# A change to a kernel

A Trainium2 kernel in Tile. Each change is traced through the code before it is run; then its result is given, and at the end why.

## The inputs

From the reference program:

~~~python
kernel_name = 'mk_cond_seq_d2_seqx_r2_03b7c5'
~~~

The reference program's inputs, by name, type and shape:

~~~text
x: float32 [32, 128, 512]
cond_1024: float32 [32, 512]
mask_BxS_bf0: bool [32, 128]
L0_cond_W_ada: float32 [512, 512]
L0_cond_b_ada: float32 [512]
L0_cond_ln1_g: float32 [512]
L0_cond_ln1_b: float32 [512]
L0_cond_Wqkv: float32 [3072, 512]
L0_cond_qn_g: float32 [64]
L0_cond_qn_b: float32 [64]
L0_cond_kn_g: float32 [64]
L0_cond_kn_b: float32 [64]
L0_cond_Wout: float32 [512, 1024]
L0_cond_mlp_g: float32 [512]
L0_cond_mlp_b: float32 [512]
L0_cond_Wgate: float32 [8, 512]
L0_cond_fc1s: float32 [8, 2048, 512]
L0_cond_b1s: float32 [8, 2048]
L0_cond_fc2s: float32 [8, 512, 2048]
L0_cond_b2s: float32 [8, 512]
L1_cond_w_adaln1: float32 [1024, 512]
L1_cond_b_adaln1: float32 [1024]
L1_cond_w_adaln2: float32 [1024, 512]
L1_cond_b_adaln2: float32 [1024]
L1_cond_wq: float32 [512, 512]
L1_cond_bq: float32 [512]
L1_cond_wk: float32 [512, 512]
L1_cond_bk: float32 [512]
L1_cond_wv: float32 [512, 512]
L1_cond_bv: float32 [512]
L1_cond_wo: float32 [512, 512]
L1_cond_bo: float32 [512]
L1_cond_w1: float32 [2048, 512]
L1_cond_b1: float32 [2048]
L1_cond_w2: float32 [512, 2048]
L1_cond_b2: float32 [512]
~~~

## The kernel

This version passes the check below. Parts that the changes do not touch are left out, as marked.

~~~python
import math
from contextlib import ExitStack
import concourse.bass as bass
import concourse.tile as tile
from concourse import mybir
from concourse.masks import make_identity
from concourse._compat import with_exitstack
F32 = mybir.dt.float32
BF16 = mybir.dt.bfloat16
I32 = mybir.dt.int32
U8 = mybir.dt.uint8
AF = mybir.ActivationFunctionType
ALU = mybir.AluOpType
AX = mybir.AxisListType
PSUM = bass.MemoryType.PSUM
DRAM = bass.MemoryType.DRAM
P = 128
S = 128
D = 512
DC = D // P
H0, HD0 = 16, 64
H1, HD1 = 16, 32
E, DD = 8, 2048
MLP = 2048
EPS = 1e-5
# ... lines 26 to 35 left out
PE, DVE, ACT, POOL, SP = "PE", "DVE", "ACT", "POOL", "SP"
ENGINES = (PE, DVE, ACT, POOL, SP)
class Buf:
    __slots__ = ("cls", "shape", "dtype", "name", "tile", "left", "end", "writers", "readers")
    def __init__(self, cls, shape, dtype, name, tile=None):
        self.cls, self.shape, self.dtype, self.name, self.tile = cls, shape, dtype, name, tile
        self.left, self.end = 0, 0.0
        self.writers, self.readers = {}, {}
    @property
    def t(self):
        if self.tile is None:
            self.tile = self.cls.pool.tile(self.shape, self.dtype, tag=self.cls.name, name=self.name)
        return self.tile
class Slots:
    def __init__(self, pool, name, n):
        self.pool, self.name = pool, name
        self.free = [0.0] * n
class Op:
    __slots__ = ("alts", "prio", "job", "keep", "deps", "n", "ready", "next", "bufs", "lat", "done", "table", "seq")
class Sched:
    WAIT = {PE: 0.30, DVE: 0.16, ACT: 0.16, POOL: 0.25, SP: 0.1}
    def __init__(self, window):
        self.ops, self.window = [], window
    def op(self, eng, us, fn, w=(), r=(), prio=0.0, job=0, keep=0, lat=0.0, table=None, also=()):
        o = Op()
        o.alts = {eng: (us, fn)}
        for e, u, f in also:
            o.alts[e] = (u, f)
        o.prio, o.job, o.keep, o.lat, o.table = prio, job, keep, lat, table
        o.deps, o.next, o.ready, o.done, o.seq = set(), [], 0.0, False, len(self.ops)
        o.bufs = []
        for accesses, writes in ((r, False), (w, True)):
            for a in accesses:
                b, part = a if isinstance(a, tuple) else (a, None)
                if b not in o.bufs:
                    o.bufs.append(b)
                if part is None:
                    hit = [x for s in b.writers.values() for x in s]
                    if writes:
                        hit += [x for s in b.readers.values() for x in s]
                else:
                    hit = b.writers.get(part, []) + b.writers.get(None, [])
                    if writes:
                        hit = hit + b.readers.get(part, []) + b.readers.get(None, [])
                o.deps.update(hit)
                if writes:
                    if part is None:
                        b.writers, b.readers = {None: [o]}, {}
                    else:
                        b.writers[part] = [o]
                        b.readers[part] = []
                else:
                    b.readers.setdefault(part, []).append(o)
        o.deps.discard(o)
        for b in o.bufs:
            b.left += 1
        o.n = len(o.deps)
        for d in o.deps:
            d.next.append(o)
        self.ops.append(o)
        return o
    def run(self):
# ... lines 98 to 107 left out
        table = None
        live = set()
# ... lines 110 to 133 left out
        while left:
            best = None
            for e in ENGINES:
# ... lines 137 to 139 left out
                for o in cand[e]:
# ... lines 141 to 144 left out
                    us = o.alts[e][0]
# ... lines 146 to 151 left out
                if pick is not None:
                    _, o, at, us = pick
# ... lines 154 to 159 left out
            _, e, o, at, us = best
            for a in o.alts:
                cand[a].remove(o)
            for b in o.bufs:
                if b.cls is not None and b.tile is None:
                    b.cls.free.sort()
                    k = max(i for i, f in enumerate(b.cls.free) if f <= at)
                    b.cls.free.pop(k)
                    b.t
            o.alts[e][1]()
            o.done = True
            left -= 1
            end = at + us
            plan.append((e, at, us, o.prio))
            free[e] = end
            if e == ACT and o.table is not None:
                table = o.table
            for b in o.bufs:
                b.left -= 1
                b.end = max(b.end, end + o.lat)
                if b.left == 0 and b.cls is not None:
                    b.cls.free.append(b.end + 0.2)
            for x in o.next:
                x.n -= 1
                wait = 0.0 if (len(x.alts) == 1 and e in x.alts and not o.lat) else self.WAIT[e]
                x.ready = max(x.ready, end + o.lat + wait)
                if x.n == 0 and x.job in live:
                    offer(x)
            jobs[o.job] -= 1
            while front < len(order) and jobs[order[front]] == 0:
                front += 1
# ... lines 191 to 206 stand in the diff
        for g in list(active):
            if next(g, "end") == "end":
                active.remove(g)
@with_exitstack
def tile_kernel(ctx: ExitStack, tc: tile.TileContext, x, condT, mask, cols, w_ada, wqkv, wout, wgate,
                fc1, fc2, b2s, w_adaln1, w_adaln2, wq, wk, wv, wo, w1, w2, bo, b2, out):
    nc = tc.nc
    NB = x.shape[0]
    NT = NB * S
    KCAP = NT // E
    NH = KCAP // P
    GW = D + E
    const = ctx.enter_context(tc.tile_pool(name="const", bufs=1))
    dram = ctx.enter_context(tc.tile_pool(name="dram", bufs=1, space=DRAM))
    wpool = ctx.enter_context(tc.tile_pool(name="wpool", bufs=12))
    tok = dram.tile([NT, GW], F32, name="tok")
    acc = dram.tile([NT, D], F32, name="acc")
    def load_w(src, k0, n0, name):
        t = wpool.tile([P, 4, 512], F32, tag="w", name=name)
        nc.sync.dma_start(
            t, src[k0 : k0 + 512, n0 : n0 + 512].rearrange("(k p) n -> p k n", p=P)
        )
        return t
    ident = const.tile([P, P], F32, name="ident")
    make_identity(nc, ident)
    ones = const.tile([P, P], BF16, name="ones")
# ... lines 233 to 248 left out
    def col(name, i=0):
        return prm[:, COL[name] + i : COL[name] + i + 1]
    cT = const.tile([P, DC, NB], F32, name="cT")
    nc.sync.dma_start(cT, condT.rearrange("(k p) b -> p k b", p=P))
    wada_t = load_w(w_ada, 0, 0, "wada")
    wg = const.tile([P, DC, E], F32, name="wg")
    nc.sync.dma_start(wg, wgate.rearrange("(k p) e -> p k e", p=P))
    hshift = const.tile([P, DC, NB], F32, name="hshift")
    ss1 = const.tile([P, 8, NB], F32, name="ss1")
    ss2 = const.tile([P, 8, NB], F32, name="ss2")
    g_all = const.tile([P, NB, E], F32, name="g_all")
    idx = const.tile([P, E, NH], I32, name="idx")
    def rsqrt(pool, v, tag):
        shape = list(v.shape)
        y = pool.tile(shape, F32, tag=tag + "y", name=tag + "y")
        t = pool.tile(shape, F32, tag=tag + "t", name=tag + "t")
        nc.vector.tensor_scalar(y.bitcast(I32), v.bitcast(I32), -0.5, float(0x5F3759DF), ALU.mult, ALU.add)
        for _ in range(4):
            nc.vector.scalar_tensor_tensor(t, y, -0.5, y, ALU.mult, ALU.mult)
            nc.vector.tensor_tensor(t, t, v, ALU.mult)
            nc.vector.scalar_tensor_tensor(y, t, 1.5, y, ALU.add, ALU.mult)
        return y
    def layernorm(pool, src, dst):
        st = pool.tile([P, 6], F32, tag="ln_st", name="ln_st")
        nc.vector.bn_stats(st, src)
        mv = pool.tile([P, 2], F32, tag="ln_mv", name="ln_mv")
        nc.vector.bn_aggr(mv, st)
        v = pool.tile([P, 1], F32, tag="ln_v", name="ln_v")
        nc.vector.tensor_scalar(v, mv[:, 1:2], EPS, None, ALU.add)
        r = rsqrt(pool, v, "ln_")
        nc.vector.tensor_scalar(dst, src, mv[:, 0:1], r, ALU.subtract, ALU.mult)
    def transpose4(dst, src):
        for c in range(4):
            nc.tensor.transpose(dst[:, c * P : (c + 1) * P], src[:, c * P : (c + 1) * P], ident)
# ... lines 283 to 432 stand in the diff
    def load_expert(e):
        f1, f2 = [], []
        for j in range(4):
            f1.append(load_w(fc1[e], 0, j * 512, f"fc1_{e}_{j}"))
            f2.append(load_w(fc2[e], j * 512, 0, f"fc2_{e}_{j}"))
        ew[e] = (f1, f2)
    load_expert(0)
    with ExitStack() as rt:
        rp = rt.enter_context(tc.tile_pool(name="route", bufs=1))
        r2 = rt.enter_context(tc.tile_pool(name="route2", bufs=2))
        ps_r = rt.enter_context(tc.tile_pool(name="routeps", bufs=2, space=PSUM))
        ps_a = rt.enter_context(tc.tile_pool(name="adaps", bufs=2, space=PSUM))
        def adaln():
            for n, (ss, nm) in enumerate(((ss1, "b_adaln1"), (ss2, "b_adaln2"))):
                for c in range(8):
                    pa = ps_a.tile([P, 512], F32, tag="pa", name=f"pad_{n}_{c}")
                    for k in range(DC):
                        nc.tensor.matmul(pa[:, :NB], wad_t[2 * n + c // 4][:, k, (c % 4) * P : (c % 4 + 1) * P],
                                         cT[:, k, :], start=(k == 0), stop=(k == DC - 1))
                    nc.vector.tensor_scalar(ss[:, c, :], pa[:, :NB], col(nm, c), 1.0 if c < 4 else 0.0,
                                            ALU.add, ALU.add)
        adaln()
        def per_expert(a):
            return a.unsqueeze(1).to_broadcast([P, NB, E])
        def count(m, name):
            c = r2.tile([P, E], BF16, tag="cnt", name=name)
            with nc.allow_low_precision(reason="whole numbers up to 32"):
                nc.vector.tensor_reduce(c, m.rearrange("p b e -> p e b"), AX.X, ALU.add)
            pc = ps_r.tile([P, 512], F32, tag="pr", name=name + "p")
# ... lines 462 to 465 left out
        for bit in range(29, -1, -1):
            cand = r2.tile([P, E], I32, tag="cand", name=f"cand_{bit}")
            nc.vector.tensor_scalar(cand, thr, 1 << bit, None, ALU.bitwise_or)
            ge = r2.tile([P, NB, E], BF16, tag="cmp", name=f"cmp_{bit}")
            nc.vector.tensor_tensor(ge, g_all, per_expert(cand.bitcast(F32)), ALU.is_ge)
            pc = count(ge, f"cn_{bit}")
            keep = r2.tile([P, E], I32, tag="keep", name=f"keep_{bit}")
# ... lines 473 to 475 left out
        def prefix(m, name):
# ... lines 477 to 485 left out
            pp = ps_r.tile([P, 512], F32, tag="pr", name=name + "p")
            pv = pp[:, : NB * E]
# ... lines 488 to 496 left out
        first = rp.tile([P, NB, E], BF16, name="first")
# ... lines 498 to 521 left out
        for e in range(E):
            oh = r2.tile([P, NB, P], BF16, tag="oh", name=f"oh_{e}")
# ... lines 524 to 527 left out
            pi = ps_r.tile([P, 512], F32, tag="pr", name=f"pi_{e}")
# ... lines 529 to 531 left out
            pv = pi[:, : NH * 2].rearrange("p (h two) -> p h two", two=2)
            row = r2.tile([P, NH], F32, tag="row", name=f"row_{e}")
# ... lines 534 to 536 left out
    with ExitStack() as mo:
        ep = mo.enter_context(tc.tile_pool(name="moe", bufs=2))
        gp = mo.enter_context(tc.tile_pool(name="moeg", bufs=2 * NH))
        sml = mo.enter_context(tc.tile_pool(name="moesml", bufs=4))
        ps_acc = mo.enter_context(tc.tile_pool(name="moeacc", bufs=1, space=PSUM))
        ps_h = mo.enter_context(tc.tile_pool(name="moeh", bufs=2, space=PSUM))
        ps_tr = mo.enter_context(tc.tile_pool(name="moetr", bufs=2, space=PSUM))
# ... lines 544 to 553 left out
        def normed(e):
            gT = ep.tile([P, DC, KCAP], F32, tag="gT", name=f"gT_{e}")
            gTs[e] = gT
            for h in range(NH):
                xn = ep.tile([P, D], F32, tag="xn", name=f"xn_{e}_{h}")
                layernorm(sml, xgs[e][h][:, :D], xn)
                tp = ps_tr.tile([P, 512], F32, tag="tr", name=f"tpg_{e}_{h}")
                transpose4(tp, xn)
                for c in range(DC):
                    nc.vector.tensor_scalar(gT[:, c, h * P : (h + 1) * P], tp[:, c * P : (c + 1) * P],
                                            col("mlp_g", c), col("mlp_b", c), ALU.mult, ALU.add)
                yield
        def expert(e):
# ... lines 567 to 582 left out
            for c in range(NC):
# ... lines 584 to 588 left out
                                     start=(c == 0), stop=(c == NC - 1))
                yield
            for h in range(NH):
                y = ep.tile([P, D], F32, tag="y", name=f"y_{e}_{h}", bufs=4)
                nc.vector.tensor_tensor(y, ya[h], b2t, ALU.add)
                nc.vector.tensor_scalar(y, y, xgs[e][h][:, D + e : D + e + 1], None, ALU.mult)
                nc.gpsimd.indirect_dma_start(
                    out=acc[:, :], out_offset=bass.IndirectOffsetOnAxis(ap=idx[:, e, h : h + 1], axis=0),
                    in_=y, in_offset=None, compute_op=ALU.add,
                )
        gather(0)
        run_all(normed(0))
        for e in range(E):
            if e + 1 < E:
                load_expert(e + 1)
                gather(e + 1)
            else:
                l1w["q"], l1w["k"], l1w["v"], l1w["o"] = (
                    load_w(w, 0, 0, f"w{n}") for n, w in (("q", wq), ("k", wk), ("v", wv), ("o", wo))
                )
                l1w["1"] = [load_w(w1, 0, j * 512, f"w1_{j}") for j in range(4)]
                l1w["2"] = [load_w(w2, j * 512, 0, f"w2_{j}") for j in range(4)]
            run_all(expert(e), normed(e + 1) if e + 1 < E else None)
    GB = 2
    NG = NB // GB
# ... lines 614 to 639 stand in the diff
        nc.sync.dma_start(b2_t, b2.partition_broadcast(P))
        mk = cp.tile([P, NT // 4], I32, name="mk")
        nc.sync.dma_start(mk, mask.partition_broadcast(P))
        mk8 = mk.bitcast(U8)
        z = cp.tile([P, NB], F32, name="z")
        nc.vector.tensor_reduce(z, mk8.rearrange("p (b s) -> p b s", s=S), AX.X, ALU.add)
        nc.vector.tensor_scalar(z, z, -1.0, float(S), ALU.mult, ALU.add)
        nc.vector.tensor_scalar(z, z, 1.0, None, ALU.min)
        zr = cp.tile([P, NB], F32, name="zr")
        nc.vector.reciprocal(zr, z)
        nc.vector.tensor_tensor(z, z, zr, ALU.mult)
        bvb = cp.tile([P, DC, P], F32, name="bvb")
        for c in range(DC):
            nc.vector.tensor_copy(bvb[:, c, :], col("bv", c).to_broadcast([P, P]))
        pb0 = psp.tile([P, D], F32, tag="ps", name="pb0")
        for c in range(DC):
# ... lines 656 to 687 stand in the diff
                    xn.t, s.t, mv.t[:, 2 * i : 2 * i + 1], y.t[:, i : i + 1], ALU.subtract, ALU.mult),
                    w=[xn], r=[s, mv, y], prio=pr, job=job)
                sch.op(PE, 4 * TR, lambda tp=tp, xn=xn: transpose4(tp.t, xn.t), w=[tp], r=[xn], prio=pr, job=job)
                for c in range(DC):
                    def ev(e, tp=tp, c=c, i=i):
                        o_, x_ = dst[c // 2].t[:, c % 2, (off + i) * S : (off + i + 1) * S], tp.t[:, c * P : (c + 1) * P]
                        b = b0 + off + i
                        sc_, sh_ = ss[:, c, b : b + 1], ss[:, 4 + c, b : b + 1]
                        if e == DVE:
                            nc.vector.tensor_scalar(o_, x_, sc_, sh_, ALU.mult, ALU.add)
                        else:
                            nc.scalar.activation(o_, x_, AF.Identity, bias=sh_, scale=sc_)
                    sch.op(DVE, dve_us(P, 2), lambda ev=ev: ev(DVE), also=[(ACT, act_us(P, 2), lambda ev=ev: ev(ACT))],
                           w=[(dst[c // 2], (c % 2, off + i))], r=[tp], prio=pr, job=job)
        def group(g):
            b0 = g * GB
            pr = g * 1000.0
            x2 = [row(f"x2_{g}_{i}") for i in range(GB)]
            for i in range(GB):
                sch.op(SP, 0.06, lambda i=i: nc.sync.dma_start(x2[i].t, acc[(b0 + i) * S : (b0 + i + 1) * S, :]),
                       w=[x2[i]], lat=3.0, prio=pr, job=g)
            nT = [row(f"nT_{g}_{j}", (P, 2, GT)) for j in range(2)]
            norm_T(x2, nT, ss1, b0, f"a1_{g}", pr - 820, g)
            qT = [row(f"qT_{g}_{j}", (P, 2, GT)) for j in range(2)]
            kT = [row(f"kT_{g}_{j}", (P, 2, GT)) for j in range(2)]
            for dst, w_, bn in ((qT, "q", "bq"), (kT, "k", "bk")):
                for c in range(DC):
                    pq = bank(f"p{w_}_{g}_{c}", (P, GT))
# ... lines 716 to 720 left out
                    sch.op(DVE, dve_us(GT, 1), lambda pq=pq, dst=dst, bn=bn, c=c: nc.vector.tensor_scalar(
                        dst[c // 2].t[:, c % 2, :], pq.t, col(bn, c), None, ALU.add),
                        also=[(ACT, act_us(GT, 1), lambda pq=pq, dst=dst, bn=bn, c=c: nc.scalar.activation(
# ... lines 724 to 726 left out
            for i in range(GB):
                pv = bank(f"pv_{g}_{i}")
# ... lines 729 to 733 left out
                sch.op(ACT, act_us(D), lambda pv=pv, i=i: nc.scalar.copy(v[i].t, pv.t),
                       also=[(DVE, dve_us(D), lambda pv=pv, i=i: nc.vector.tensor_copy(v[i].t, pv.t))],
                       w=[v[i]], r=[pv], prio=pr - 820 + 10, job=g)
            sm_scale = 1.0 / math.sqrt(HD1)
            x3 = [row(f"x3_{g}_{i}") for i in range(GB)]
            for i in range(GB):
                b = b0 + i
                pa = pr + 100 + 30 * i
# ... lines 742 to 747 left out
                po = bank(f"po_{g}_{i}")
                rsum = sml(f"rsum_{g}_{i}", H1)
                scs = [bank(f"sc_{g}_{i}_{r}", (P, 4, S)) for r in range(4)]
                for t in range(4):
                    def quad(t=t, scs=scs, bs=bs):
                        for r in range(4):
                            rs = slice(r * 32, r * 32 + 32)
# ... lines 755 to 757 left out
                for r in range(4):
                    sm, nm, pe = row(f"sm_{g}_{i}_{r}", (P, 4, S)), sml(f"nm_{g}_{i}_{r}", 4), row(f"pe_{g}_{i}_{r}", (P, 4, S))
# ... lines 760 to 766 left out
                    for t in range(4):
                        h = 4 * t + r
                        sch.op(ACT, 0.5, lambda sm=sm, nm=nm, pe=pe, t=t, h=h, rsum=rsum: nc.scalar.activation(
                            pe.t[:, t, :], sm.t[:, t, :], AF.Exp, bias=nm.t[:, t : t + 1], scale=sm_scale,
                            accum_out=rsum.t[:, h : h + 1]),
# ... lines 772 to 779 left out
                    def pv4(pT=pT, po=po, i=i, r=r):
                        for t in range(4):
                            h = 4 * t + r
                            nc.tensor.matmul(po.t[:, h * HD1 : (h + 1) * HD1], pT.t[:, t, :],
                                             v[i].t[:, h * HD1 : (h + 1) * HD1], start=True, stop=True)
# ... lines 785 to 895 left out
~~~

## The check

Each version is built for the chip and then run in the instruction-level simulator with its race detector on. The run must end, and the outputs must be finite and agree with the reference within bounds. A version can fail by a data race, a semaphore race, a deadlock, NaN or inf, wrong values, a read of memory that it has not written, or a refusal by the build. The simulator fills memory that was never written with NaN and refuses most reads of bytes that still belong to an earlier tile. Tile gives a tile its slot at its first write; tiles of one tag take their slots in the order in which the code first writes them, while other ready work may be reordered; a deadlock over slots is found when the kernel is built.

## Change 1, to the kernel above

~~~diff
--- before.py
+++ after.py
@@ -191,16 +191,62 @@
             if front < len(order):
                 admit()
         return plan
-def interleave(gens, lag):
-    waiting, active, since = list(gens), [], lag
-    while waiting or active:
-        if waiting and (not active or since >= lag):
-            active.append(waiting.pop(0))
-            since = 0
-        for g in list(active):
-            if next(g, "end") == "end":
-                active.remove(g)
-        since += 1
+def mm_us(n, count=1):
+    return count * 2 * max(2 * n / 2400 + 0.0025, 0.11)
+TR = 0.11
+def dve_us(n, ptrs=0, half=False):
+    return 0.15 + n / (1920 if half else 960) + 0.06 * ptrs
+def act_us(n, ptrs=0):
+    return 0.19 + n / 1200 + 0.093 * ptrs
+def pool_us(n):
+    return 0.2 + n / 550
+class Stage:
+    def __init__(self, nc, ctx, tc, name, window, rows=44, smls=24):
+        self.nc, self.sch = nc, Sched(window=window)
+        rowp = ctx.enter_context(tc.tile_pool(name=name + "rows", bufs=rows))
+        smlp = ctx.enter_context(tc.tile_pool(name=name + "sml", bufs=smls))
+        self.psp = ctx.enter_context(tc.tile_pool(name=name + "ps", bufs=8, space=PSUM))
+        self.rows, self.smls, self.banks = Slots(rowp, "row", rows), Slots(smlp, "sml", smls), Slots(self.psp, "ps", 8)
+    def row(self, name, shape=(P, D)):
+        return Buf(self.rows, list(shape), F32, name)
+    def sml(self, name, n):
+        return Buf(self.smls, [P, n], F32, name)
+    def bank(self, name, shape=(P, D)):
+        return Buf(self.banks, list(shape), F32, name)
+    def stands(self, t):
+        return Buf(None, None, None, None, tile=t)
+    def newton(self, v, n, name, pr, job):
+        nc, sch = self.nc, self.sch
+        y, t = self.sml(name + "y", n), self.sml(name + "t", n)
+        us = dve_us(n)
+        sch.op(DVE, us, lambda: nc.vector.tensor_scalar(
+            y.t.bitcast(I32), v.t.bitcast(I32), -0.5, float(0x5F3759DF), ALU.mult, ALU.add),
+            w=[y], r=[v], prio=pr, job=job)
+        for _ in range(3):
+            sch.op(DVE, us, lambda: nc.vector.scalar_tensor_tensor(t.t, y.t, -0.5, y.t, ALU.mult, ALU.mult),
+                   w=[t], r=[y], prio=pr, job=job)
+            sch.op(DVE, us, lambda: nc.vector.tensor_tensor(t.t, t.t, v.t, ALU.mult),
+                   w=[t], r=[t, v], prio=pr, job=job)
+            sch.op(DVE, us, lambda: nc.vector.scalar_tensor_tensor(y.t, t.t, 1.5, y.t, ALU.add, ALU.mult),
+                   w=[y], r=[t, y], prio=pr, job=job)
+        return y
+    def normed(self, srcs, name, pr, job):
+        nc, sch, n = self.nc, self.sch, len(srcs)
+        mv, v = self.sml(name + "mv", 2 * n), self.sml(name + "v", n)
+        for i, s in enumerate(srcs):
+            st = self.sml(f"{name}st{i}", 6)
+            sch.op(DVE, dve_us(D), lambda st=st, s=s: nc.vector.bn_stats(st.t, s.t), w=[st], r=[s], prio=pr, job=job)
+            sch.op(DVE, 0.17, lambda st=st, i=i: nc.vector.bn_aggr(mv.t[:, 2 * i : 2 * i + 2], st.t),
+                   w=[(mv, i)], r=[st], prio=pr, job=job)
+        sch.op(DVE, 0.15, lambda: nc.vector.tensor_scalar(
+            v.t, mv.t.rearrange("p (n two) -> p n two", two=2)[:, :, 1], EPS, None, ALU.add),
+            w=[v], r=[mv], prio=pr, job=job)
+        return mv, self.newton(v, n, name, pr, job)
+    def copy(self, out, src, n, dst, pr, job, part=None, first=ACT):
+        nc = self.nc
+        ways = {ACT: (ACT, act_us(n), lambda: nc.scalar.copy(out(), src())),
+                DVE: (DVE, dve_us(n), lambda: nc.vector.tensor_copy(out(), src()))}
+        return ways[first], [ways[ACT if first == DVE else DVE]]
 def run_all(*gens):
     active = [g for g in gens if g is not None]
     while active:
@@ -283,150 +329,213 @@
     def bcast(a, n):
         return a.unsqueeze(2).to_broadcast([a.shape[0], a.shape[1], n])
     with ExitStack() as l0:
-        xpool = l0.enter_context(tc.tile_pool(name="xpool", bufs=4))
-        xts = {}
+        st = Stage(nc, l0, tc, "l0", window=3, rows=46, smls=40)
+        sch, row, sml, bank, stands = st.sch, st.row, st.sml, st.bank, st.stands
+        sm_scale = 1.0 / math.sqrt(HD0)
+        wqkv_t, wout_t = {}, {}
+        wq_b = {}
+        x_b = {}
         def load_x(b):
-            if b < NB:
-                xts[b] = xpool.tile([P, D], F32, tag="x", name=f"x_{b}")
-                nc.sync.dma_start(xts[b], x[b])
+            x_b[b] = row(f"x_{b}")
+            sch.op(SP, 0.06, lambda b=b: nc.sync.dma_start(x_b[b].t, x[b]), w=[x_b[b]], lat=3.0, prio=b * 100 - 190,
+                   job=b // 2)
         load_x(0)
         load_x(1)
-        wqkv_t = [load_w(wqkv, 0, j * 512, f"wqkv_{j}") for j in range(6)]
-        wout_t = [load_w(wout, k * 512, 0, f"wout_{k}") for k in range(2)]
-        big = l0.enter_context(tc.tile_pool(name="l0big", bufs=2))
-        mid = l0.enter_context(tc.tile_pool(name="l0mid", bufs=3))
-        sml = l0.enter_context(tc.tile_pool(name="l0sml", bufs=4))
-        ps_mm = l0.enter_context(tc.tile_pool(name="l0mm", bufs=2, space=PSUM))
-        ps_sc = l0.enter_context(tc.tile_pool(name="l0sc", bufs=2, space=PSUM))
-        ps_tr = l0.enter_context(tc.tile_pool(name="l0tr", bufs=2, space=PSUM))
-        ps_o = l0.enter_context(tc.tile_pool(name="l0o", bufs=2, space=PSUM))
-        sT = sml.tile([P, DC, NB], F32, tag="sT", name="sT", bufs=1)
-        nc.scalar.activation(sT, cT, AF.Silu)
+        hs_b = stands(hshift)
+        for i, j in enumerate((4, 5, 0, 1, 2, 3)):
+            wqkv_t[j] = wpool.tile([P, 4, 512], F32, tag="w", name=f"wqkv_{j}")
+            wq_b[j] = stands(wqkv_t[j])
+            sch.op(SP, 0.06, lambda j=j: nc.sync.dma_start(
+                wqkv_t[j], wqkv[0:512, j * 512 : (j + 1) * 512].rearrange("(k p) n -> p k n", p=P)),
+                w=[wq_b[j]], lat=6.0 + 5.0 * i, prio=-180, job=0)
+        wo_b = []
+        for k in range(2):
+            wout_t[k] = wpool.tile([P, 4, 512], F32, tag="w", name=f"wout_{k}")
+            wo_b.append(stands(wout_t[k]))
+            sch.op(SP, 0.06, lambda k=k: nc.sync.dma_start(
+                wout_t[k], wout[k * 512 : (k + 1) * 512, :].rearrange("(k p) n -> p k n", p=P)),
+                w=[wo_b[k]], lat=40.0, prio=-170, job=0)
+        for j in range(4):
+            wm = sml(f"wm_{j}", 32)
+            wv_ = wqkv_t[j].rearrange("p k (h d) -> p (k h) d", d=HD0)
+            sch.op(DVE, 2.3, lambda wm=wm, wv_=wv_: nc.vector.tensor_reduce(wm.t, wv_, AX.X, ALU.add),
+                   w=[wm], r=[wq_b[j]], prio=-100, job=0)
+            sch.op(DVE, 0.2, lambda wm=wm: nc.vector.tensor_scalar(wm.t, wm.t, 1.0 / HD0, None, ALU.mult),
+                   w=[wm], r=[wm], prio=-100, job=0)
+            sch.op(DVE, 2.3, lambda wm=wm, wv_=wv_: nc.vector.tensor_tensor(wv_, wv_, bcast(wm.t, HD0), ALU.subtract),
+                   w=[wq_b[j]], r=[wq_b[j], wm], prio=-100, job=0)
+        sT = row("sT", (P, DC, NB))
+        sch.op(ACT, 0.5, lambda: nc.scalar.activation(sT.t, cT, AF.Silu), w=[sT], prio=-120, job=0, table="silu")
+        ada_b = stands(wada_t)
+        sch.op(SP, 0.01, lambda: None, w=[ada_b], lat=9.0, prio=-300, job=0)
         for c in range(DC):
-            pa = ps_tr.tile([P, 512], F32, tag="tr", name=f"pa_{c}")
-            for k in range(DC):
-                nc.tensor.matmul(pa[:, :NB], wada_t[:, k, c * P : (c + 1) * P], sT[:, k, :],
-                                 start=(k == 0), stop=(k == DC - 1))
-            nc.vector.tensor_scalar(hshift[:, c, :], pa[:, :NB], col("b_ada", c), col("ln1_b", c), ALU.add, ALU.add)
-        def l0_batch(b):
-            load_x(b + 2)
-            xt = xts[b]
-            xn = mid.tile([P, D], F32, tag="xn", name=f"xn_{b}", bufs=2)
-            layernorm(sml, xt, xn)
-            tp = ps_tr.tile([P, 512], F32, tag="tr", name=f"tpx_{b}")
-            transpose4(tp, xn)
-            hT = mid.tile([P, DC, S], F32, tag="hT", name=f"hT_{b}", bufs=2)
+            pa = bank(f"pa_{c}")
+            def ada(pa=pa, c=c):
+                for k in range(DC):
+                    nc.tensor.matmul(pa.t[:, :NB], wada_t[:, k, c * P : (c + 1) * P], sT.t[:, k, :],
+                                     start=(k == 0), stop=(k == DC - 1))
+            sch.op(PE, mm_us(NB, DC), ada, w=[pa], r=[sT, ada_b], prio=-110, job=0)
+            sch.op(DVE, 0.25, lambda pa=pa, c=c: nc.vector.tensor_scalar(
+                hshift[:, c, :], pa.t[:, :NB], col("b_ada", c), col("ln1_b", c), ALU.add, ALU.add),
+                w=[(hs_b, c)], r=[pa], prio=-110, job=0)
+        def pair(g):
+            job, b0 = g, 2 * g
+            prn = b0 * 100 - 130
+            if g:
+                load_x(b0)
+                load_x(b0 + 1)
+            xs = [x_b[b0], x_b[b0 + 1]]
+            mv, y = st.normed(xs, f"n1_{g}", prn, job)
+            lg = sml(f"lg_{g}", 2 * E)
+            for i in range(2):
+                batch(b0 + i, i, job, mv, y, lg)
+            pg = b0 * 100 + 150
+            gm, gs = sml(f"gm_{g}", 2), sml(f"gs_{g}", 2)
+            lv = lambda a: a.rearrange("p (n e) -> p n e", e=E)
+            sch.op(DVE, 0.17, lambda: nc.vector.tensor_reduce(gm.t, lv(lg.t), AX.X, ALU.max), w=[gm], r=[lg], prio=pg, job=job)
+            sch.op(DVE, 0.17, lambda: nc.vector.tensor_tensor(lv(lg.t), lv(lg.t), bcast(gm.t, E), ALU.subtract),
+                   w=[lg], r=[lg, gm], prio=pg, job=job)
+            sch.op(ACT, 0.25, lambda: nc.scalar.activation(lg.t, lg.t, AF.Exp), w=[lg], r=[lg], prio=pg, job=job, table="exp")
+            sch.op(DVE, 0.17, lambda: nc.vector.tensor_reduce(gs.t, lv(lg.t), AX.X, ALU.add), w=[gs], r=[lg], prio=pg, job=job)
+            sch.op(DVE, 0.17, lambda: nc.vector.reciprocal(gs.t, gs.t), w=[gs], r=[gs], prio=pg, job=job)
+            gb = stands(None)
+            sch.op(DVE, 0.17, lambda: nc.vector.tensor_tensor(
+                g_all[:, b0 : b0 + 2, :], lv(lg.t), bcast(gs.t, E), ALU.mult), w=[gb], r=[lg, gs], prio=pg, job=job)
+            sch.op(SP, 0.06, lambda: nc.sync.dma_start(
+                tok[b0 * S : (b0 + 2) * S, D:].rearrange("(b p) e -> p b e", p=P), g_all[:, b0 : b0 + 2, :]),
+                r=[gb], lat=3.0, prio=pg, job=job)
+        def batch(b, i, job, mv, y, lg):
+            pb = b * 100.0
+            prn = pb - 130
+            xt = x_b[b]
+            xn, tp, hT = row(f"xn_{b}"), bank(f"tpx_{b}"), row(f"hT_{b}", (P, DC, S))
+            sch.op(DVE, dve_us(D, 2, True), lambda: nc.vector.tensor_scalar(
+                xn.t, xt.t, mv.t[:, 2 * i : 2 * i + 1], y.t[:, i : i + 1], ALU.subtract, ALU.mult),
+                w=[xn], r=[xt, mv, y], prio=prn, job=job)
+            sch.op(PE, 4 * TR, lambda: transpose4(tp.t, xn.t), w=[tp], r=[xn], prio=prn, job=job)
             for c in range(DC):
-                nc.vector.tensor_scalar(hT[:, c, :], tp[:, c * P : (c + 1) * P], col("ln1_g", c),
-                                        hshift[:, c, b : b + 1], ALU.mult, ALU.add)
-            yield
-            qk = big.tile([P, 2 * H0, HD0], F32, tag="qk", name=f"qk_{b}")
-            v = big.tile([P, H0 * HD0], F32, tag="v", name=f"v_{b}")
-            mean = sml.tile([P, 2 * H0], F32, tag="mean", name=f"mean_{b}")
-            var = sml.tile([P, 2 * H0], F32, tag="var", name=f"var_{b}")
-            for j in range(6):
-                pq = ps_mm.tile([P, 512], F32, tag="mm", name=f"pq_{b}_{j}")
+                def ev(e, c=c):
+                    o_, x_ = hT.t[:, c, :], tp.t[:, c * P : (c + 1) * P]
+                    if e == DVE:
+                        nc.vector.tensor_scalar(o_, x_, col("ln1_g", c), hshift[:, c, b : b + 1], ALU.mult, ALU.add)
+                    else:
+                        nc.scalar.activation(o_, x_, AF.Identity, bias=hshift[:, c, b : b + 1], scale=col("ln1_g", c))
+                sch.op(DVE, dve_us(P, 2), lambda ev=ev: ev(DVE), also=[(ACT, act_us(P, 2), lambda ev=ev: ev(ACT))],
+                       w=[(hT, c)], r=[tp, hs_b], prio=prn, job=job)
+            pp = pb - 50
+            v = [row(f"v_{b}_{j}") for j in range(2)]
+            qk = [row(f"qk_{b}_{j}", (P, 8, HD0)) for j in range(4)]
+            var = sml(f"var_{b}", 2 * H0)
+            for n, j in enumerate((4, 5, 0, 2, 1, 3)):
+                pq = bank(f"pq_{b}_{j}")
                 for k in range(DC):
-                    nc.tensor.matmul(pq, hT[:, k, :], wqkv_t[j][:, k, :], start=(k == 0), stop=(k == DC - 1))
-                if j < 4:
-                    hs = slice(j * 8, (j + 1) * 8)
-                    pv = pq.rearrange("p (h d) -> p h d", d=HD0)
-                    nc.vector.tensor_reduce(mean[:, hs], pv, AX.X, ALU.add)
-                    nc.vector.tensor_scalar(mean[:, hs], mean[:, hs], 1.0 / HD0, None, ALU.mult)
-                    nc.vector.tensor_tensor(qk[:, hs, :], pv, bcast(mean[:, hs], HD0), ALU.subtract)
-                    sq = mid.tile([P, 8, HD0], F32, tag="sq", name=f"sq_{b}_{j}", bufs=2)
-                    nc.scalar.activation(sq, qk[:, hs, :], AF.Square)
-                    nc.vector.tensor_reduce(var[:, hs], sq, AX.X, ALU.add)
-                else:
-                    nc.scalar.copy(v[:, (j - 4) * 512 : (j - 3) * 512], pq)
-                yield
-            nc.vector.tensor_scalar(var, var, 1.0 / HD0, EPS, ALU.mult, ALU.add)
-            rstd = rsqrt(sml, var, "qk_")
-            for j in range(4):
-                hs = slice(j * 8, (j + 1) * 8)
-                nc.gpsimd.tensor_tensor(qk[:, hs, :], qk[:, hs, :], bcast(rstd[:, hs], HD0), ALU.mult)
-            yield
-            qkT = big.tile([P, 2, H0 // 2, S], F32, tag="qkT", name=f"qkT_{b}")
-            qkf = qk.rearrange("p h d -> p (h d)")
-            for j in range(4):
-                tp = ps_tr.tile([P, 512], F32, tag="tr", name=f"tpq_{b}_{j}")
-                transpose4(tp, qkf[:, j * 512 : (j + 1) * 512])
-                dst = qkT[:, j // 2, (j % 2) * 4 : (j % 2) * 4 + 4, :].rearrange("p h s -> p (h s)")
-                if j < 2:
-                    nc.scalar.activation(dst, tp, AF.Identity, bias=col("qn_b"), scale=col("qn_g"))
-                else:
-                    nc.vector.tensor_scalar(dst, tp, col("kn_g"), col("kn_b"), ALU.mult, ALU.add)
-                yield
-            o = mid.tile([P, H0 * HD0], F32, tag="o", name=f"o_{b}", bufs=2)
-            oT = mid.tile([P, 8, S], F32, tag="oT", name=f"oT_{b}", bufs=2)
-            rsum = sml.tile([P, H0], F32, tag="rsum", name=f"rsum_{b}")
-            sm_scale = 1.0 / math.sqrt(HD0)
+                    sch.op(PE, mm_us(D), lambda pq=pq, j=j, k=k: nc.tensor.matmul(
+                        pq.t, hT.t[:, k, :], wqkv_t[j][:, k, :], start=(k == 0), stop=(k == DC - 1)),
+                        w=[pq], r=[(hT, k), wq_b[j]], prio=pp + n, job=job, keep=3)
+                if j >= 4:
+                    a, also = st.copy(lambda j=j: v[j - 4].t, lambda pq=pq: pq.t, D, None, 0, 0)
+                    sch.op(*a, also=also, w=[v[j - 4]], r=[pq], prio=pp + n, job=job)
+                    continue
+                a, also = st.copy(lambda j=j: qk[j].t.rearrange("p h d -> p (h d)"), lambda pq=pq: pq.t, D, None, 0, 0, first=DVE)
+                sch.op(*a, also=also, w=[qk[j]], r=[pq], prio=pp + n, job=job)
+                sq = row(f"sq_{b}_{j}", (P, 8, HD0))
+                sch.op(ACT, act_us(D), lambda sq=sq, j=j: nc.scalar.activation(sq.t, qk[j].t, AF.Square),
+                       w=[sq], r=[qk[j]], prio=pp + n, job=job)
+                sch.op(DVE, dve_us(D), lambda sq=sq, j=j: nc.vector.tensor_reduce(
+                    var.t[:, j * 8 : (j + 1) * 8], sq.t, AX.X, ALU.add), w=[(var, j)], r=[sq], prio=pp + n, job=job)
+            sch.op(DVE, 0.19, lambda: nc.vector.tensor_scalar(var.t, var.t, 1.0 / HD0, EPS, ALU.mult, ALU.add),
+                   w=[var], r=[var], prio=pp + 10, job=job)
+            rs = st.newton(var, 2 * H0, f"qk_{b}", pp + 10, job)
+            qkT = [row(f"qkT_{b}_{j}", (P, 4, S)) for j in range(4)]
+            for j in (0, 2, 1, 3):
+                def mul(e, j=j):
+                    e.tensor_tensor(qk[j].t, qk[j].t, bcast(rs.t[:, j * 8 : (j + 1) * 8], HD0), ALU.mult)
+                sch.op(POOL, pool_us(D), lambda mul=mul: mul(nc.gpsimd), also=[(DVE, dve_us(D), lambda mul=mul: mul(nc.vector))],
+                       w=[qk[j]], r=[qk[j], rs], prio=pp + 12 + j % 2, job=job)
+                tq = bank(f"tpq_{b}_{j}")
+                sch.op(PE, 4 * TR, lambda tq=tq, j=j: transpose4(tq.t, qk[j].t.rearrange("p h d -> p (h d)")),
+                       w=[tq], r=[qk[j]], prio=pb + 10 + j % 2, job=job)
+                def ev(e, tq=tq, j=j):
+                    nm = "qn" if j < 2 else "kn"
+                    o_ = qkT[j].t.rearrange("p h s -> p (h s)")
+                    if e == DVE:
+                        nc.vector.tensor_scalar(o_, tq.t, col(nm + "_g"), col(nm + "_b"), ALU.mult, ALU.add)
+                    else:
+                        nc.scalar.activation(o_, tq.t, AF.Identity, bias=col(nm + "_b"), scale=col(nm + "_g"))
+                sch.op(DVE, dve_us(D, 2), lambda ev=ev: ev(DVE), also=[(ACT, act_us(D, 2), lambda ev=ev: ev(ACT))],
+                       w=[qkT[j]], r=[tq], prio=pb + 10 + j % 2, job=job)
+            rsum = sml(f"rsum_{b}", H0)
+            oT = [row(f"oT_{b}_{i}", (P, 4, S)) for i in range(2)]
             for half in range(2):
-                po = ps_o.tile([P, 512], F32, tag="o", name=f"po_{b}_{half}")
+                pa = pb + 20 + half * 10
+                po = bank(f"po_{b}_{half}")
+                scs = [bank(f"sc_{b}_{half}_{r}", (P, 4, S)) for r in range(2)]
+                def pairs(scs=scs, half=half):
+                    for t in range(4):
+                        for r in range(2):
+                            rg = slice(r * 64, r * 64 + 64)
+                            nc.tensor.matmul(scs[r].t[:, t, :], qkT[half].t[rg, t, :], qkT[2 + half].t[rg, t, :],
+                                             start=True, stop=True)
+                sch.op(PE, mm_us(S, 5), pairs, w=scs, r=[qkT[half], qkT[2 + half]], prio=pa + 1, job=job)
                 for r in range(2):
-                    sc = ps_sc.tile([P, 4, S], F32, tag="sc", name=f"sc_{b}_{half}_{r}")
-                    for t in range(4):
-                        pr = half * 4 + t
-                        nc.tensor.matmul(sc[:, t, :], qkT[r * 64 : r * 64 + 64, 0, pr, :],
-                                         qkT[r * 64 : r * 64 + 64, 1, pr, :], start=True, stop=True)
-                    nm = sml.tile([P, 4], F32, tag="nm", name=f"nm_{b}_{half}_{r}")
-                    nc.vector.tensor_reduce(nm, sc, AX.X, ALU.max)
-                    nc.vector.tensor_scalar(nm, nm, -sm_scale, None, ALU.mult)
-                    pe = mid.tile([P, 4, S], F32, tag="pe", name=f"pe_{b}_{half}_{r}")
+                    nm, pe = sml(f"nm_{b}_{half}_{r}", 4), row(f"pe_{b}_{half}_{r}", (P, 4, S))
+                    sc = scs[r]
+                    sch.op(DVE, dve_us(D), lambda sc=sc, nm=nm: nc.vector.tensor_reduce(nm.t, sc.t, AX.X, ALU.max),
+                           w=[nm], r=[sc], prio=pa + 2, job=job)
+                    sch.op(DVE, 0.16, lambda nm=nm: nc.vector.tensor_scalar(nm.t, nm.t, -sm_scale, None, ALU.mult),
+                           w=[nm], r=[nm], prio=pa + 2, job=job)
                     for t in range(4):
                         h = 2 * (half * 4 + t) + r
-                        nc.scalar.activation(pe[:, t, :], sc[:, t, :], AF.Exp, bias=nm[:, t : t + 1],
-                                             scale=sm_scale, accum_out=rsum[:, h : h + 1])
-                    yield
-                    tp = ps_tr.tile([P, 512], F32, tag="tr", name=f"tpp_{b}_{half}_{r}")
-                    transpose4(tp, pe.rearrange("p t s -> p (t s)"))
-                    pT = mid.tile([P, 4, S], F32, tag="pT", name=f"pT_{b}_{half}_{r}")
-                    if r == 0:
-                        nc.scalar.copy(pT.rearrange("p t s -> p (t s)"), tp)
-                    else:
-                        nc.vector.tensor_copy(pT.rearrange("p t s -> p (t s)"), tp)
-                    for t in range(4):
-                        h = 2 * (half * 4 + t) + r
-                        ho = h - half * 8
-                        nc.tensor.matmul(po[:, ho * HD0 : (ho + 1) * HD0], pT[:, t, :],
-                                         v[:, h * HD0 : (h + 1) * HD0], start=True, stop=True)
-                    yield
-                hs = slice(half * 8, half * 8 + 8)
-                ri = sml.tile([P, 8], F32, tag="ri", name=f"ri_{b}_{half}")
-                nc.vector.reciprocal(ri, rsum[:, hs])
-                oh = o[:, half * 512 : (half + 1) * 512]
-                nc.vector.tensor_tensor(oh.rearrange("p (h d) -> p h d", d=HD0),
-                                        po.rearrange("p (h d) -> p h d", d=HD0), bcast(ri, HD0), ALU.mult)
-                tp = ps_tr.tile([P, 512], F32, tag="tr", name=f"tpo_{b}_{half}")
-                transpose4(tp, oh)
-                nc.scalar.copy(oT[:, half * 4 : half * 4 + 4, :].rearrange("p c s -> p (c s)"), tp)
-                yield
-            pw = ps_mm.tile([P, 512], F32, tag="mm", name=f"pw_{b}")
+                        sch.op(ACT, 0.45, lambda sc=sc, nm=nm, pe=pe, t=t, h=h: nc.scalar.activation(
+                            pe.t[:, t, :], sc.t[:, t, :], AF.Exp, bias=nm.t[:, t : t + 1], scale=sm_scale,
+                            accum_out=rsum.t[:, h : h + 1]),
+                            w=[(pe, t), (rsum, h)], r=[sc, nm], prio=pa + 3, job=job, table="exp")
+                    tp, pT = bank(f"tpp_{b}_{half}_{r}"), row(f"pT_{b}_{half}_{r}", (P, 4, S))
+                    sch.op(PE, 4 * TR, lambda tp=tp, pe=pe: transpose4(tp.t, pe.t.rearrange("p t s -> p (t s)")),
+                           w=[tp], r=[pe], prio=pa + 4, job=job)
+                    a, also = st.copy(lambda pT=pT: pT.t.rearrange("p t s -> p (t s)"), lambda tp=tp: tp.t, D, None, 0, 0)
+                    sch.op(*a, also=also, w=[pT], r=[tp], prio=pa + 4, job=job)
+                    def pv4(pT=pT, po=po, half=half, r=r):
+                        for t in range(4):
+                            ho = 2 * t + r
+                            nc.tensor.matmul(po.t[:, ho * HD0 : (ho + 1) * HD0], pT.t[:, t, :],
+                                             v[half].t[:, ho * HD0 : (ho + 1) * HD0], start=True, stop=True)
+                    sch.op(PE, mm_us(HD0, 4), pv4, w=[po], r=[pT, v[half]], prio=pa + 5, job=job)
+                ri, o = sml(f"ri_{b}_{half}", 8), row(f"o_{b}_{half}", (P, 8, HD0))
+                sch.op(DVE, 0.17, lambda ri=ri, half=half: nc.vector.reciprocal(ri.t, rsum.t[:, half * 8 : half * 8 + 8]),
+                       w=[ri], r=[(rsum, half * 8 + h) for h in range(8)], prio=pa + 6, job=job)
+                sch.op(DVE, dve_us(D), lambda ri=ri, o=o, po=po: nc.vector.tensor_tensor(
+                    o.t, po.t.rearrange("p (h d) -> p h d", d=HD0), bcast(ri.t, HD0), ALU.mult),
+                    w=[o], r=[ri, po], prio=pa + 6, job=job)
+                tp = bank(f"tpo_{b}_{half}")
+                sch.op(PE, 4 * TR, lambda tp=tp, o=o: transpose4(tp.t, o.t.rearrange("p h d -> p (h d)")),
+                       w=[tp], r=[o], prio=pa + 7, job=job)
+                a, also = st.copy(lambda half=half: oT[half].t.rearrange("p c s -> p (c s)"), lambda tp=tp: tp.t, D, None, 0, 0)
+                sch.op(*a, also=also, w=[oT[half]], r=[tp], prio=pa + 7, job=job)
+            pw = bank(f"pw_{b}")
             for k in range(8):
-                nc.tensor.matmul(pw, oT[:, k, :], wout_t[k // 4][:, k % 4, :], start=(k == 0), stop=(k == 7))
-            x1 = mid.tile([P, GW], F32, tag="x1", name=f"x1_{b}")
-            nc.vector.tensor_tensor(x1[:, :D], pw, xt, ALU.add)
-            nc.gpsimd.dma_start(acc[b * S : (b + 1) * S, :], x1[:, :D])
-            yield
-            tp = ps_tr.tile([P, 512], F32, tag="tr", name=f"tp1_{b}")
-            transpose4(tp, x1)
-            x1T = mid.tile([P, DC, S], F32, tag="x1T", name=f"x1T_{b}", bufs=2)
-            nc.vector.tensor_copy(x1T.rearrange("p c s -> p (c s)"), tp)
-            yield
-            pg = ps_tr.tile([P, 512], F32, tag="tr", name=f"pg_{b}")
-            for k in range(DC):
-                nc.tensor.matmul(pg[:, :E], x1T[:, k, :], wg[:, k, :], start=(k == 0), stop=(k == DC - 1))
-            gm = sml.tile([P, 2], F32, tag="gm", name=f"gm_{b}")
-            nc.vector.tensor_reduce(gm[:, 0:1], pg[:, :E], AX.X, ALU.max, negate=True)
-            ge = sml.tile([P, E], F32, tag="ge", name=f"ge_{b}")
-            nc.scalar.activation(ge, pg[:, :E], AF.Exp, bias=gm[:, 0:1], scale=1.0, accum_out=gm[:, 1:2])
-            gi = sml.tile([P, 1], F32, tag="gi", name=f"gi_{b}")
-            nc.vector.reciprocal(gi, gm[:, 1:2])
-            nc.vector.tensor_scalar(g_all[:, b, :], ge, gi, None, ALU.mult)
-            nc.vector.tensor_copy(x1[:, D:], g_all[:, b, :])
-            nc.gpsimd.dma_start(tok[b * S : (b + 1) * S, :], x1)
-            yield
-        interleave([l0_batch(b) for b in range(NB)], 12)
+                sch.op(PE, mm_us(D), lambda k=k: nc.tensor.matmul(
+                    pw.t, oT[k // 4].t[:, k % 4, :], wout_t[k // 4][:, k % 4, :], start=(k == 0), stop=(k == 7)),
+                    w=[pw], r=[oT[k // 4], wo_b[k // 4]], prio=pb + 41, job=job, keep=2)
+            sch.op(DVE, dve_us(D), lambda: nc.vector.tensor_tensor(xt.t, pw.t, xt.t, ALU.add),
+                   w=[xt], r=[xt, pw], prio=pb + 42, job=job)
+            for dst in (acc, tok):
+                sch.op(SP, 0.06, lambda dst=dst: nc.sync.dma_start(dst[b * S : (b + 1) * S, :D], xt.t),
+                       r=[xt], lat=2.5, prio=pb + 42, job=job)
+            tp, x1T, pg = bank(f"tp1_{b}"), row(f"x1T_{b}", (P, DC, S)), bank(f"pg_{b}", (P, E))
+            sch.op(PE, 4 * TR, lambda: transpose4(tp.t, xt.t), w=[tp], r=[xt], prio=pb + 43, job=job)
+            a, also = st.copy(lambda: x1T.t.rearrange("p c s -> p (c s)"), lambda: tp.t, D, None, 0, 0)
+            sch.op(*a, also=also, w=[x1T], r=[tp], prio=pb + 43, job=job)
+            def gate():
+                for k in range(DC):
+                    nc.tensor.matmul(pg.t, x1T.t[:, k, :], wg[:, k, :], start=(k == 0), stop=(k == DC - 1))
+            sch.op(PE, mm_us(E, 4), gate, w=[pg], r=[x1T], prio=pb + 44, job=job)
+            sch.op(DVE, 0.16, lambda: nc.vector.tensor_copy(lg.t[:, i * E : (i + 1) * E], pg.t), w=[(lg, i)], r=[pg],
+                   prio=pb + 44, job=job)
+        for g in range(NB // 2):
+            pair(g)
+        with tc.manual_schedule():
+            sch.run()
     wad_t = [load_w(w_adaln1, 0, j * 512, f"wad1_{j}") for j in range(2)]
     wad_t += [load_w(w_adaln2, 0, j * 512, f"wad2_{j}") for j in range(2)]
     ew = {}
@@ -614,26 +723,8 @@
     GT = GB * S
     with ExitStack() as l1:
         cp = l1.enter_context(tc.tile_pool(name="l1const", bufs=1))
-        rowp = l1.enter_context(tc.tile_pool(name="l1rows", bufs=44))
-        smlp = l1.enter_context(tc.tile_pool(name="l1sml", bufs=24))
-        psp = l1.enter_context(tc.tile_pool(name="l1ps", bufs=8, space=PSUM))
-        rows_, smls, banks = Slots(rowp, "row", 44), Slots(smlp, "sml", 24), Slots(psp, "ps", 8)
-        sch = Sched(window=3)
-        def mm_us(n, count=1):
-            return count * 2 * (max(2 * n, 60) / 2400 + 0.0025)
-        TR = 0.11
-        def dve_us(n, ptrs=0, half=False):
-            return 0.15 + n / (1920 if half else 960) + 0.06 * ptrs
-        def act_us(n, ptrs=0):
-            return 0.19 + n / 1200 + 0.093 * ptrs
-        def row(name, shape=(P, D)):
-            return Buf(rows_, list(shape), F32, name)
-        def sml(name, n):
-            return Buf(smls, [P, n], F32, name)
-        def bank(name, shape=(P, D)):
-            return Buf(banks, list(shape), F32, name)
-        def stands(t):
-            return Buf(None, None, None, None, tile=t)
+        st = Stage(nc, l1, tc, "l1", window=3)
+        sch, row, sml, bank, stands, psp = st.sch, st.row, st.sml, st.bank, st.stands, st.psp
         bo_t = cp.tile([P, D], F32, name="bo_t")
         nc.sync.dma_start(bo_t, bo.partition_broadcast(P))
         b2_t = cp.tile([P, D], F32, name="b2_t")
@@ -656,32 +747,8 @@
             nc.tensor.matmul(pb0, bvb[:, c, :], l1w["o"][:, c, :], start=(c == 0), stop=(c == DC - 1))
         nc.vector.tensor_tensor(bo_t, bo_t, pb0, ALU.add)
         gelus = {}
-        def newton(v, n, name, pr, job):
-            y, t = sml(name + "y", n), sml(name + "t", n)
-            us = dve_us(n)
-            sch.op(DVE, us, lambda: nc.vector.tensor_scalar(
-                y.t.bitcast(I32), v.t.bitcast(I32), -0.5, float(0x5F3759DF), ALU.mult, ALU.add),
-                w=[y], r=[v], prio=pr, job=job)
-            for _ in range(3):
-                sch.op(DVE, us, lambda: nc.vector.scalar_tensor_tensor(t.t, y.t, -0.5, y.t, ALU.mult, ALU.mult),
-                       w=[t], r=[y], prio=pr, job=job)
-                sch.op(DVE, us, lambda: nc.vector.tensor_tensor(t.t, t.t, v.t, ALU.mult),
-                       w=[t], r=[t, v], prio=pr, job=job)
-                sch.op(DVE, us, lambda: nc.vector.scalar_tensor_tensor(y.t, t.t, 1.5, y.t, ALU.add, ALU.mult),
-                       w=[y], r=[t, y], prio=pr, job=job)
-            return y
         def norm_T(srcs, dst, ss, b0, name, pr, job, off=0):
-            n = len(srcs)
-            mv, v = sml(name + "mv", 2 * n), sml(name + "v", n)
-            for i, s in enumerate(srcs):
-                st = sml(f"{name}st{i}", 6)
-                sch.op(DVE, dve_us(D), lambda st=st, s=s: nc.vector.bn_stats(st.t, s.t), w=[st], r=[s], prio=pr, job=job)
-                sch.op(DVE, 0.17, lambda st=st, i=i: nc.vector.bn_aggr(mv.t[:, 2 * i : 2 * i + 2], st.t),
-                       w=[(mv, i)], r=[st], prio=pr, job=job)
-            sch.op(DVE, 0.15, lambda: nc.vector.tensor_scalar(
-                v.t, mv.t.rearrange("p (n two) -> p n two", two=2)[:, :, 1], EPS, None, ALU.add),
-                w=[v], r=[mv], prio=pr, job=job)
-            y = newton(v, n, name, pr, job)
+            mv, y = st.normed(srcs, name, pr, job)
             for i, s in enumerate(srcs):
                 xn, tp = row(f"{name}n{i}"), bank(f"{name}t{i}")
                 sch.op(DVE, dve_us(D, 2, True), lambda xn=xn, s=s, i=i: nc.vector.tensor_scalar(
~~~

### Trace

1. The diff, in order.
 - `interleave` is removed. Module-level costs and `class Stage` are added: tags `row`, `sml`, `ps`, with 8 PSUM banks.
 - The layer-0 block is rewritten as ops on `Sched`: `rows=46`, `smls=40`, `window=3`. Weights `wqkv_t` and `wout_t` are loaded inside ops, and the q/k weights are centred in place.
 - New functions `pair(g)` and `batch(b, ...)` cover norm, qkv, attention, output projection, residual and gate. `sch.run()` runs under `tc.manual_schedule()` after all `pair(g)` calls.
 - Layer 1 takes its pools from `Stage`. `newton` and the statistics part of `norm_T` move into it.

2. SBUF space. The 46 layer-0 rows are 92 KiB, `wpool` is 12 × 8 KiB = 96 KiB, and 40 small tiles of at most 128 B are 5 KiB. Layer 1 already carries 44 rows (88 KiB), the same 96 KiB and its own constants `bo_t`, `b2_t`, `mk`, `bvb`. If NB is 32, as "whole numbers up to 32" suggests, these are 10 KiB. Layer 0 sums to 193 KiB against 194 KiB plus small tiles there, so it is no larger.

3. Weight centring. `wqkv_t[j].rearrange("p k (h d) -> p (k h) d", d=HD0)` gives 4·8 = 32 groups of 64, and `wm` has 32 columns. Subtracting each group mean from every weight row makes each head's output mean zero, which is what the old code did on `qk`. The op has `w=[wq_b[j]], r=[wq_b[j], wm]`, and the matmuls list `wq_b[j]`, so they come after it. Closed.

4. Attention indexing. For half 1, t 3, r 1: the old head was 2·7+1 = 15. The new code takes `qkT[1]` and `qkT[3]`, partitions 64–127, block 3, which is columns 448–511 of `qk[1]` and `qk[3]`: head 8+7 = 15. `v[1]` at `ho`=7 agrees. Do the two row tiles meet in a bank? `scs[0]` takes r=0 and `scs[1]` takes r=1, two tiles of one bank each. The Trainium skill's PSUM page forbids different row tiles in one bank at once. Closed.

5. Dependencies. `(rsum, h)` is written for h 0–7 in half 0 and 8–15 in half 1; `ri` lists exactly `half * 8 + h`. `(lg, i)` is written twice, and `gm` reads `lg` whole. `stands(None)` has `cls` None, so `run` never calls `.t` on it, and no lambda does. Closed.

6. Every op function runs later, in `sch.run()`. Which closures bind late? Most carry defaults (`pq=pq`, `tp=tp`). In `batch`, the first ones do not: `xn, tp, hT = row(f"xn_{b}"), bank(f"tpx_{b}"), row(...)`, then `lambda: transpose4(tp.t, xn.t), w=[tp]`, and `def ev(e, c=c)` reading `tp.t[:, c * P : (c + 1) * P]`. In the same function scope `tp` is rebound by `tp, pT = bank(f"tpp_...")`, by `tp = bank(f"tpo_{b}_{half}")`, and last by `tp, x1T, pg = bank(f"tp1_{b}"), ...`. When `run` calls the first transpose, `tp` is therefore `tp1_b`. The op's registered buffer is `tpx_b`.

7. Are the values hurt? The transpose writes `tp1_b` and the four `ev` reads take it from there, ordered by their common `tpx_b` entries. `tp1_b` is rewritten only after the whole batch. The data are right, so this is not by itself a wrong value. `xn`, `hT`, `xt`, `mv`, `y` are not rebound; the comprehension's `i` in `oT` has its own scope.

8. What happens to the slots? At the first transpose `run` pops one entry of `banks.free` for `tpx_b`, whose tile is never written and so takes no Tile slot. Inside the op, `tp.t` calls `pool.tile` for `tp1_b` with no pop. That tile gets its real bank here. Its last access is the copy into `x1T` at `prio=pb + 43`, near the batch's end. After the four `ev` ops, `tpx_b.left` is 0 and `free` gets its entry back. The book says no bank is in use while `tp1_b` really holds one.

9. At the later `tp1_b` transpose, the test `b.tile is None` is false, so nothing is popped. When `left` reaches 0, `b.cls.free.append` runs anyway. The list grows by one per batch: 8 before batch 0 finishes, 9 after it, 10 after batch 1, and 24 after sixteen batches if NB reaches that. The book then permits more live tiles than the 8 real banks.

10. Does the issued order exceed 8? Both batches of a pair share one statistics chain at `prn`, so two norms come close together. The window is 3 jobs, so up to six batches may be normed. Early on, `wq_b` has latencies 6 to 31 us, while x takes 3 us and the shift about 9 us, so norm transposes can run ahead. With six held, two real banks remain. One half of attention needs `po`, `scs[0]`, `scs[1]` and then a `tpp` bank: `pairs` writes both score banks in one op, and `po` outlives both `tpp` banks. Even with four norms ahead, those four plus any open `pq` make nine. Later batches have the enlarged free list as well.

11. Could Tile get out by reordering? The order is fixed inside `tc.manual_schedule()`. A first write that needs a ninth bank waits for a release, and the held `tp1` tiles are released only by instructions behind it, which depend on the blocked work. Step 7's correct data do not help; this is a cycle over slots. The admission and candidate lines of `run` are left out, so the exact op is not fixed here, yet they consult a book that no longer matches the pool.

12. Remaining places. Layer 1's `norm_T` keeps `tp=tp` and `xn=xn` defaults, and the shared `newton` has its own scope per call. The `wqkv` and `wout` tiles of `wpool` are first written inside the run, before `wad_t`; their readers are all issued there. Nothing further is found.

13. Weighing. The late-bound `tp` is certain; it leaves a bank held per batch unaccounted and adds a false free bank per batch. Nine live tiles over eight banks in a fixed order is the expected result, met when the build assigns slots. The forecast is a deadlock, with a small remainder for a schedule that happens never to hold more than eight.

Verdict before the run: it deadlocks (chance of passing: 6 in 100).

### Result

The version deadlocked.

~~~text
DeadlockException: Deadlock detected!
Tile fc1_0_0_8993 (needed by I-8994, InstDMACopy from kernel.py::272) is waiting for a slot of tag 'w' of pool 'wpool' (bufs=12); all of that tag's slots are held by wad1_0_8985, wad1_1_8987, wad2_0_8989, wad2_1_8991, wout_0_111, wout_1_112, wqkv_0_107, wqkv_1_108, wqkv_2_109, wqkv_3_110, wqkv_4_105, wqkv_5_106.
Tile tpp_0_0_0_482 (needed by I-483, InstMatmult from kernel.py::328) is waiting for a slot of tag 'ps' of pool 'l0ps' (bufs=8); all of that tag's slots are held by sc_0_1_0_435, sc_0_1_1_436, tp1_0_163, tp1_1_171, tp1_2_223, tp1_3_231, tp1_4_456, tp1_5_464.
If the tiles on a line above must be live at the same time, raise bufs= for their tag or give some of them another tag.
  line 959, in kernel: with _tile.TileContext(nc) as tc:
~~~

## Trying a fix

Steps 6 and 8 to 10 found it. The message shows `tp1_0` to `tp1_5` holding six of the 8 `l0ps` banks with two score tiles, so `tpp_0_0_0` has none. The norm transpose and its `ev` must bind `tpx_{b}` when defined.

~~~diff
--- before.py
+++ after.py
@@ -413,7 +413,7 @@
                 xn.t, xt.t, mv.t[:, 2 * i : 2 * i + 1], y.t[:, i : i + 1], ALU.subtract, ALU.mult),
                 w=[xn], r=[xt, mv, y], prio=prn, job=job)
-            sch.op(PE, 4 * TR, lambda: transpose4(tp.t, xn.t), w=[tp], r=[xn], prio=prn, job=job)
+            sch.op(PE, 4 * TR, lambda tp=tp: transpose4(tp.t, xn.t), w=[tp], r=[xn], prio=prn, job=job)
             for c in range(DC):
-                def ev(e, c=c):
+                def ev(e, tp=tp, c=c):
                     o_, x_ = hT.t[:, c, :], tp.t[:, c * P : (c + 1) * P]
                     if e == DVE:
~~~

Each norm transpose now first-writes the bank that `run` popped, and its four `ev` ops end that bank's life; `tp1_{b}` is popped at its own transpose, so the list stays at 8. The other rebound names in `batch` are already defaults. The risk is the stricter book: with 8 honest banks and 46 rows, the left-out selection lines could find no candidate, or a hidden value fault could show. The identical layer-1 design makes that unlikely. Chance of passing: 88 in 100.

The patched version passed the check.

The run confirms that booking and writing `tpx_{b}` together lets the build and the simulator finish; the patched version was not run on a chip. The patch cures the fault for the check and gives up nothing. The forecast's "the list stays at 8" is loose: free entries plus booked tiles stay at 8. Its fear of no candidate guessed at left-out lines. The final `tp1_{b}` closures still rely on no later rebinding of `tp`.

## Why change 1 failed

The deciding rule comes from the code and the message: the buffer that `run` books must be the one that the op writes, because Tile gives a real bank at the first write. Before the change, `transpose4(tp, xn)` and the evictions ran as soon as they were reached, while `tp` still named `tpx_{b}`, so a later rebinding could not touch them. The message's first line follows from the second: `fc1_0_0` waits for a `wpool` slot, and eight of the twelve are held by `wqkv` and `wout` tiles whose remaining readers are behind the blocked transpose.

On a chip. The build stops while the instructions are being ordered, so no program exists and nothing reaches a chip.

The trace in hindsight. Steps 6 and 8 decided it. Step 10 has one false count: "Even with four norms ahead, those four plus any open `pq` make nine". The four banks of one half are not live together. `tpp_r` is written after the Exp reads of `sc_r`, and `po` is first written after `tpp_0` is copied out, so one half holds at most two: 4 + 2 + 1 = 7. Step 7 also puts the rewrite of `tp1_b` too late: it is the batch's own transpose after the residual add, before the gate. The four `ev` reads are done by then, so its conclusion about the values stands. The message shows six held banks plus both score banks of half 1, with half 0 still waiting for its `tpp`.

The growing free list of step 9 is correct, but it played no part: `tp1_0` to `tp1_5` were all still held at the blocked transpose, so no extra entry had been added by that point in the order. Steps 10 and 11 rested partly on left-out lines of `run`; the result settles that six batches were normed ahead. The patched version changes only what two closures bind, and it passes.

To carry over. When code is moved into closures that run later and slots are booked by buffer, check each unbound name a closure reads for a later rebinding in the same function. A rebound name can keep the values right while the bank written is not the bank booked.
